# A change to a kernel

A Trainium2 kernel in raw Bass. Each change is traced through the code before it is run; then its result is given, and at the end why.

## The kernel

This version passes the check below. Parts that the changes do not touch are left out, as marked.

~~~python
import concourse.bass as bass
from concourse import mybir
from contextlib import ExitStack
F32 = mybir.dt.float32
F16 = mybir.dt.float16
BF16 = mybir.dt.bfloat16
I32 = mybir.dt.int32
U32 = mybir.dt.uint32
ALU = mybir.AluOpType
ACT = mybir.ActivationFunctionType
X_AXIS = mybir.AxisListType.X
P = 128
EPS = 1e-5
def gated_cross_attention_then_routed_ffn(nc, x, ctx_in, ind, g_attn, g_ffn, wq, wk, wv, wo,
                                          wr, br, w1, b1, w2, b2, out):
    B, NQ, D = x.shape
    KEYS = ctx_in.shape[1]
    HD = 64
    H = wq.shape[1] // HD
    NE, _, F = w1.shape
    DK = D // P
    FC = F // P
    PAIRS = H // 2
    HK = H * KEYS
    KC = -(-HK // P)
    HKP = KC * P
    T = B * NQ // P
    assert B == 2 and D == 256 and T == 16 and F == 1024 and NE == 8
    HPB = 512 // KEYS
    BANKS = [(h0, min(HPB, H - h0)) for h0 in range(0, H, HPB)]
    NB = len(BANKS)
    PPB = HPB // 2
    SC_A = 64.0
    SC_P = 1024.0
    SC_VW = 16.0
    SC_W1 = 64.0
    SC_W2 = 256.0
    NTOK = B * NQ
    CAP = NTOK + P
    NT = (NTOK + NE * (P - 1)) // P
    RW = D + 4
    PAD_ID = 4095.0
    rowbuf = nc.dram_tensor("rowbuf", (NE * CAP + P, RW), F32, kind="Internal").ap()
    vwbuf = nc.dram_tensor("vwbuf", (B, HK, D), F32, kind="Internal").ap()
    outf = out.rearrange("b n d -> (b n) d")
    ctx = ExitStack()
    with ctx:
        def sb(name, shape, dt):
            return ctx.enter_context(nc.sbuf_tensor(name, shape, dt))
        def sem(name):
            return ctx.enter_context(nc.semaphore(name))
        WE = 2 * F
        WALL = sb("WALL", [P, NE, 4, WE], F16)
        wflat = WALL[:, :, :, :].rearrange("p e q n -> p (e q n)")
        EXP = 4 * WE
        def early(expert, n, off=0):
            a = expert * EXP + 2 * off
            return wflat[:, a:a + 2 * n].bitcast(F32)
# ... lines 59 to 77 left out
        stage = sb("stage", [P, 2, WE], F32)
        vwf = stage[0:KEYS, :, :].rearrange("p r (h d) -> p r h d", d=D)
        row = sb("row", [P, 2, RW], F32)
        ident = sb("ident", [P, P], F32)
        upper = sb("upper", [P, P], BF16)
        ones = sb("ones", [P, P], BF16)
        wr_s = sb("wr_s", [P, DK, NE], F32)
# ... lines 85 to 94 left out
        mv2 = sb("mv2", [P, 2], F32)
        ve2 = sb("ve2", [P, 1], F32)
        mx = sb("mx", [P, H], F32)
        nb = sb("nb", [P, H], F32)
        z = sb("z", [P, 2, H], F32)
        rz = sb("rz", [P, 2, H], F32)
        sc8 = sb("sc8", [P, NE], F32)
        top8 = sb("top8", [P, NE], F32)
        idx8 = sb("idx8", [P, NE], U32)
        idxf = sb("idxf", [P, 1], F32)
        iota8 = sb("iota8", [P, NE], F32)
        onehot = sb("onehot", [P, NE], BF16)
        seen = sb("seen", [P, NE], BF16)
        junk8 = sb("junk8", [P, NE], F32)
        rank = sb("rank", [P, 1], F32)
        pos = sb("pos", [P, 2, 1], I32)
# ... lines 111 to 126 left out
        sc1 = ctx.enter_context(nc.sbuf_tensor("padrow", [P, RW], F32))
        inner = ExitStack()
        def sbi(name, shape, dt):
            return inner.enter_context(nc.sbuf_tensor(name, shape, dt))
# ... lines 131 to 136 left out
        xr = sbi("xr", [P, 2, D], F32)
        xn2 = sbi("xn2", [P, D], F32)
        xt2 = sbi("xt2", [P, DK, P], F32)
        ctx_s = sbi("ctx_s", [KEYS, B, D], F32)
        ctxT = sbi("ctxT", [P, DK, B * KEYS], F32)
        inner.close()
        inner = ExitStack()
        b2t = sbi("b2t", [P, NE, D], F32)
        ra = sbi("ra", [P, 2, RW], F32)
        rb = sbi("rb", [P, 2, RW], F32)
        xnf = sbi("xnf", [P, 2, D], F32)
        fxh = sbi("fxh", [P, 2, DK, P], F16)
        fxl = sbi("fxl", [P, 2, DK, P], F16)
        hid = sbi("hid", [P, 2, FC, P], F32)
        hh = sbi("hh", [P, 2, FC, P], F16)
        hl = sbi("hl", [P, 2, FC, P], F16)
        yt = sbi("yt", [P, D], F32)
        yo = sbi("yo", [P, 2, D], F32)
        inner.close()
        ps = [ctx.enter_context(nc.psum_tensor(f"ps{i}", [P, 512], F32)) for i in range(8)]
        S = ps[0:NB]
        PT = ps[3:6]
        O = ps[6]
        R = ps[7]
        RT, RS, RP = R[:, 0:D], R[:, D:D + NE], R[:, D + NE:D + 2 * NE]
        CPB = 4
        PTB = [(c0, min(CPB, KC - c0)) for c0 in range(0, KC, CPB)]
        ld_ctx, ld_wk, ld_wv, ld_wq, ld_wo = (sem(n) for n in ("ld_ctx", "ld_wk", "ld_wv", "ld_wq", "ld_wo"))
        ld_x = [sem("ld_x0"), sem("ld_x1")]
        ld_small = sem("ld_small")
        ld_b1 = sem("ld_b1")
        consts = sem("consts")
        passed = sem("passed")
        const_id = sem("const_id")
        bd_zero = sem("bd_zero")
        filled = sem("filled")
        act_out = sem("act_out")
        dve_out = sem("dve_out")
        gate_ok = sem("gate_ok")
        vsc_ok = sem("vsc_ok")
        ln1_st = sem("ln1_st")
        ln1_mv = sem("ln1_mv")
        ln1_ve = sem("ln1_ve")
# ... lines 180 to 185 left out
        s_sc = sem("s_sc")
        s_mx = sem("s_mx")
        s_nb = sem("s_nb")
# ... lines 189 to 195 left out
        s_pv = sem("s_pv")
        s_x2 = sem("s_x2")
        s_bs = sem("s_bs")
        s_ag = sem("s_ag")
        s_ve = sem("s_ve")
        s_rs = sem("s_rs")
        s_nr = sem("s_nr")
        s_xn = sem("s_xn")
        s_t2 = sem("s_t2")
        s_tc = sem("s_tc")
        s_ro = sem("s_ro")
        s_sb = sem("s_sb")
        s_tp = sem("s_tp")
        s_ix = sem("s_ix")
        s_if = sem("s_if")
        s_oh = sem("s_oh")
        s_px = sem("s_px")
        s_rk = sem("s_rk")
        s_po = sem("s_po")
        s_ct = sem("s_ct")
        sct = [sem("sct0"), sem("sct1")]
        ld_xr = [sem("ld_xr0"), sem("ld_xr1")]
        ld_st = [sem("ld_st0"), sem("ld_st1")]
        s_wh = sem("s_wh")
        s_wl = sem("s_wl")
# ... lines 221 to 242 left out
        NCONSTS = 13
        def wait(eng, s, v):
            if not isinstance(v, int) or v > 0:
                eng.wait_ge(s, v)
        def wait_apart(eng, s, v):
            wait(eng, s, v)
            eng.sem_inc(passed, 1)
        LAG = 5
        PEEL = 6
        def steps(eng, body):
            for s in range(PEEL):
                body(s, s % 2)
            with eng.Fori(PEEL // 2, T // 2) as q:
                body(2 * q, 0)
                body(2 * q + 1, 1)
            for s in range(T, T + LAG):
                body(s, s % 2)
        def has(s, lag):
            return not isinstance(s, int) or 0 <= s - lag < T
        FLAG = 4
        FPEEL = 6
        def fsteps(eng, body):
            for s in range(FPEEL):
                body(s, s % 2)
            with eng.Fori(FPEEL // 2, NT // 2) as q:
                body(2 * q, 0)
                body(2 * q + 1, 1)
            for s in range(NT - NT % 2, NT + FLAG):
                body(s, s % 2)
        def fhas(s, lag):
            return not isinstance(s, int) or 0 <= s - lag < NT
        WLAG = 4
        NP = 2 * NE
        def has_piece(s):
            return not isinstance(s, int) or 0 <= s - WLAG < NP
        fills = [("ctxT", 0, "D")]
# ... lines 279 to 298 left out
        def emptied(eng, n):
            who, v = released[n]
            eng.wait_ge(act_out if who == "A" else dve_out, v)
        def all_emptied(eng, kind):
            for who in "AD":
                v = max([released[n][1] for n in of_kind[kind] if released[n][0] == who], default=0)
                if v:
                    eng.wait_ge(act_out if who == "A" else dve_out, v)
        @block.sync
        def _(sp):
# ... lines 309 to 336 left out
            def body(s, par):
                if has(s, 3):
                    t = s - 3
                    wait(sp, s_x2, t - 1)
                    bt = 1 - par
                    if isinstance(s, int):
                        src = x[bt, (t // 2) * P:(t // 2 + 1) * P, :]
                    else:
                        src = x[bt, bass.ds((t - bt) * (P // 2), P), :]
                    sp.dma_start(xr[:, 1 - par, :], src).then_inc(ld_xr[1 - par], 16)
                if has_piece(s + 1):
                    p = s + 1 - WLAG
                    pp = 1 - par
                    wait(sp, s_wh, p - 1)
                    wait(sp, s_wl, p - 1)
                    if isinstance(s, int):
                        w1e, w2e = w1[p // 2], w2[p // 2]
                    else:
                        w1e = w1.rearrange("e d f -> (e d) f")[bass.ds((p - pp) * (D // 2), D), :]
                        w2e = w2.rearrange("e f d -> (e f) d")[bass.ds((p - pp) * (F // 2), F), :]
                    if pp == 0:
                        sp.dma_start(stage[:, 0, :].rearrange("p (k n) -> p k n", k=DK),
                                     w1e.rearrange("(k p) n -> p k n", p=P)).then_inc(ld_st[0], 16)
                    else:
                        sp.dma_start(stage[:, 1, :].rearrange("p (c d) -> p c d", c=FC),
                                     w2e.rearrange("(c p) d -> p c d", p=P)).then_inc(ld_st[1], 16)
            steps(sp, body)
            sp.wait_ge(s_pv, T)
            sp.wait_ge(s_ro, T)
            sp.dma_start(b2t[:, :, :].rearrange("p e d -> p (e d)"),
                         b2.rearrange("e d -> (e d)").unsqueeze(0).to_broadcast([P, NE * D])).then_inc(ld_b2, 16)
            sp.wait_ge(pad0, 1)
            sp.wait_ge(tabs_ok, 1)
            sp.dma_start(rowbuf[NE * CAP:NE * CAP + P, :], sc1[:, :]).then_inc(padded, 16)
            with sp.Fori(0, NE) as e:
                r = sp.value_load(ptab[0:1, bass.ds(e, 1)], min_val=0, max_val=NE * CAP)
                sp.dma_start(rowbuf[bass.ds(r, P), :], sc1[:, :]).then_inc(padded, 16)
            sp.wait_ge(padded, 16 * (NE + 1))
            for i in range(2):
                sp.wait_ge(sct[i], 16 * T // 2)
            def fbody(s, par):
                if fhas(s, 0):
                    wait(sp, f_xn, s - 1)
                    r = sp.value_load(rtab[0:1, bass.ds(s, 1)], min_val=0, max_val=NE * CAP)
                    sp.dma_start(ra[:, par, :], rowbuf[bass.ds(r, P), :]).then_inc(ld_ra[par], 16)
                if fhas(s, 3):
                    t = s - 3
                    wait(sp, f_yo, t - 1)
                    wait(sp, f_id, t - 1)
                    r = sp.value_load(rtab[0:1, bass.ds(t, 1)], min_val=0, max_val=NE * CAP)
                    sp.dma_start(rb[:, 1 - par, :], rowbuf[bass.ds(r, P), :]).then_inc(ld_rb[1 - par], 16)
            fsteps(sp, fbody)
        @block.gpsimd
        def _(pool):
            pool.memset(ident[:, :], 0.0).then_inc(const_id, 1)
            pool.memset(upper[:, :], 1.0).then_inc(const_id, 1)
            pool.memset(incl[:, :, :], 1.0).then_inc(const_id, 1)
            pool.wait_ge(const_id, 3)
# ... lines 395 to 398 left out
            pool.affine_select(out=incl[:, :, :], in_=incl[:, :, :], compare_op=ALU.is_ge, fill=0.0,
                               base=0, pattern=[[1, NE], [-1, NE]], channel_multiplier=0).then_inc(consts, 1)
            pool.memset(ones[:, :], 1.0).then_inc(consts, 1)
            pool.memset(seen[:, :], 0.0).then_inc(consts, 1)
            pool.memset(nhalf[:, :], -0.5).then_inc(consts, 1)
            iota = lambda dst, pattern, base, cm: pool.iota(
                dst, pattern, base=base, channel_multiplier=cm,
                allow_small_or_imprecise_dtypes=True).then_inc(consts, 1)
            iota(iota8[:, :], [[1, NE]], 0, 0)
            iota(k128[:, :, :], [[0, NE], [P, T]], 0, 0)
            iota(jrow[:, :, :], [[1, NT], [0, NE]], 0, 0)
            iota(ecap[:, :], [[CAP, NE]], 0, 0)
            for r in range(2):
                iota(row[:, r, D + 2:D + 3], [[0, 1]], r * NQ - P, 1)
            pool.memset(row[:, :, D + 3:D + 4], 0.0).then_inc(consts, 1)
            pool.memset(sc1[:, :], 0.0).then_inc(const_id, 1)
            pool.wait_ge(const_id, 4)
# ... lines 416 to 422 left out
            def body(s, par):
                if has(s, 4):
                    pool.wait_ge(s_ve, s - 4 + 1)
                    pool.tensor_tensor(row[:, par, D:D + 1], ve2[:, :], nhalf[:, 0:1], ALU.pow).then_inc(s_rs, 1)
                if has(s, 1):
                    pool.wait_ge(s_rz, s - 1 + 1)
                    pv = probs[:, 1 - par, 0:HK].rearrange("p (h k) -> p h k", h=H)
                    pool.tensor_tensor(pv, pv, rz[:, 1 - par, :].unsqueeze(2).to_broadcast([P, H, KEYS]),
                                       ALU.mult).then_inc(s_nm, 1)
                if has(s, 5):
                    wait_apart(pool, s_po, s - 5 + 1)
                    pool.indirect_dma_start(rowbuf[:, :], bass.IndirectOffsetOnAxis(pos[:, 1 - par, :], 0),
                                            row[:, 1 - par, :], None).then_inc(sct[1 - par], 16)
            steps(pool, body)
            def fbody(s, par):
                if fhas(s, 2):
                    t = s - 2
                    pool.wait_ge(f_hh, t + 1)
                    wait(pool, f_y, t - 1)
                    pool.tensor_tensor(hl[:, par, :, :], hid[:, par, :, :], hh[:, par, :, :],
                                       ALU.subtract).then_inc(f_hl, 1)
                if fhas(s, 4):
                    pool.wait_ge(f_id, s - 4 + 1)
                    pool.wait_ge(f_yo, s - 4 + 1)
                    pool.sem_inc(passed, 1)
                    pool.indirect_dma_start(outf[:, :], bass.IndirectOffsetOnAxis(ids[:, par, :], 0),
                                            yo[:, par, :], None, bounds_check=NTOK - 1,
                                            oob_is_err=False).then_inc(f_sc[par], 16)
            fsteps(pool, fbody)
            for i in range(2):
                pool.wait_ge(f_sc[i], 16 * ((NT + 1 - i) // 2))
        @block.scalar
        def _(act):
            act.dma_start(gates[:, 0:1], g_attn.unsqueeze(0).to_broadcast([P, 1])).then_inc(ld_small, 16)
            act.dma_start(gates[:, 1:2], g_ffn.unsqueeze(0).to_broadcast([P, 1])).then_inc(ld_small, 16)
            with nc.allow_non_contiguous_dma(reason="154 values, keys on partitions"):
                act.dma_start(indT[:, :], ind.rearrange("b k -> k b")).then_inc(ld_small, 16)
            act.dma_start(wr_s[:, :, :], wr.rearrange("(k p) e -> p k e", p=P)).then_inc(ld_small, 16)
            act.dma_start(br_b[:, :], br.unsqueeze(0).to_broadcast([P, NE])).then_inc(ld_small, 16)
            act.dma_start(b1r[:, :], b1.rearrange("e (c p) -> (e c) p", p=P)).then_inc(ld_b1, 16)
            act.wait_ge(ld_small, 80)
            act.activation(gates[:, 2:4], gates[:, 0:2], ACT.Tanh).then_inc(gate_ok, 1)
            for n, (kind, arg, who) in enumerate(fills):
# ... lines 466 to 472 left out
                elif kind == "a":
                    b, k, g = arg
                    h0, nh = BANKS[g]
                    act.wait_ge(filled, n + 1)
                    act.activation(ah[:, b, k, h0 * KEYS:(h0 + nh) * KEYS], bank[:, 0:nh * KEYS],
                                   ACT.Copy, scale=SC_A / HD ** 0.5).then_inc(hi_done, 1)
                elif kind == "x":
                    act.wait_ge(filled, n + 1)
                    act.activation(xth[:, :, 2 * arg * P:(2 * arg + 2) * P],
                                   bank[:, :].rearrange("p (k m) -> p k m", k=DK), ACT.Copy).then_inc(hi_done, 1)
                elif kind == "vw" and who == "A":
                    b, i = arg
                    half = i // (PAIRS // 2)
                    if b:
                        act.wait_ge(vw_st[half], 16 * b)
                    act.wait_ge(filled, n + 1)
                    act.wait_ge(vsc_ok, 1)
                    j = 2 * (i % (PAIRS // 2))
                    act.activation(vwf[:, half, j:j + 2, :].rearrange("p h d -> p (h d)"), bank[0:KEYS, :],
                                   ACT.Copy, scale=vsc[:, b:b + 1]).then_inc(act_out, 1)
            for b in range(B):
                act.wait_ge(vw_ld[b], 32)
                act.activation(vwh[:, b, :, :], vwp[b], ACT.Copy).then_inc(vw_hi, 1)
            def body(s, par):
                if has(s, 0):
                    act.wait_ge(s_nb, s + 1)
                    wait(act, s_pt, NB * (s - 1))
                    wait(act, s_rz, s - 1)
                    for g, (h0, nh) in enumerate(BANKS):
                        for h in range(h0, h0 + nh):
                            ins = act.activation(probs[:, par, h * KEYS:(h + 1) * KEYS],
                                                 S[g][:, (h - h0) * KEYS:(h - h0 + 1) * KEYS], ACT.Exp,
                                                 bias=nb[:, h:h + 1], scale=1.0 / SC_A,
                                                 accum_out=z[:, par, h:h + 1])
                        ins.then_inc(s_ex, 1)
                if has(s, 2):
                    t = s - 2
                    wait(act, s_pv, t - 1)
                    for g, (c0, n) in enumerate(PTB):
                        act.wait_ge(s_pt, NB * t + g + 1)
                        act.activation(pth[:, par, c0:c0 + n, :].rearrange("p c m -> p (c m)"),
                                       PT[g][:, 0:n * P], ACT.Copy, scale=SC_P).then_inc(s_ph, 1)
                if has(s, 4):
                    act.wait_ge(s_t2, s - 4 + 1)
                    wait(act, s_ro, s - 4)
                    act.activation(xt2[:, :, :].rearrange("p k m -> p (k m)"), RT, ACT.Copy).then_inc(s_tc, 1)
                if has_piece(s):
                    p = s - WLAG
                    if isinstance(s, int) and s >= T:
                        act.wait_ge(s_sc, NB * T)
                        act.wait_ge(s_pt, NB * min(T, s - 1))
                    act.wait_ge(ld_st[par], 16 * ((p - par) // 2 + 1) if isinstance(s, int)
                                else (p - par) * 8 + 16)
                    dst = wflat[:, bass.ds((p - par) * (EXP // 2) + par * 2 * WE, WE)]
                    act.activation(dst, stage[:, par, :], ACT.Copy, scale=(SC_W1, SC_W2)[par]).then_inc(s_wh, 1)
            steps(act, body)
            def fbody(s, par):
                if fhas(s, 1):
                    t = s - 1
                    act.wait_ge(f_xt, t + 1)
                    wait(act, f_h, 2 * (t - 1))
                    act.activation(fxh[:, 1 - par, :, :].rearrange("p k m -> p (k m)"), ps[1 - par][:, 0:D],
                                   ACT.Copy).then_inc(f_xh, 1)
                if fhas(s, 2):
                    t = s - 2
                    e = act.value_load(etab[0:1, bass.ds(t, 1)], min_val=0, max_val=NE - 1)
                    wait(act, f_hl, t - 1)
                    for g in range(2):
                        act.wait_ge(f_h, 2 * t + g + 1)
# ... lines 542 to 549 left out
        def _(pe):
            pe.wait_ge(consts, NCONSTS)
            for n, (kind, arg, who) in enumerate(fills):
# ... lines 553 to 598 left out
                elif kind == "vw":
# ... lines 600 to 603 left out
                    for j in range(2):
                        ins = pe.matmul(bank[0:KEYS, j * D:(j + 1) * D], vbd[:, a, b, j, :], wo_s[:, a, :],
                                        start=True, stop=True)
                ins.then_inc(filled, 1)
            for n in range(len(fills) - 8, len(fills)):
                emptied(pe, n)
            def body(s, par):
                if has(s, 0):
                    xs = bass.ds(s * P, P)
                    for g, (h0, nh) in enumerate(BANKS):
                        cols = slice(h0 * KEYS, (h0 + nh) * KEYS)
                        wait(pe, s_ex, NB * (s - 1) + g + 1)
                        for k in range(DK):
                            for i, (l, r) in enumerate(((xth, ah), (xth, al), (xtl, ah))):
                                ins = pe.matmul(S[g][:, 0:nh * KEYS], l[:, k, xs], r[:, par, k, cols],
                                                start=(k == 0 and i == 0), stop=(k == DK - 1 and i == 2))
                        ins.then_inc(s_sc, 1)
                if has(s, 5):
                    t = s - 5
                    pe.wait_ge(s_oh, t + 1)
                    pe.matmul(RP, upper[:, :], onehot[:, :], start=True, stop=False)
                    pe.matmul(RP, ones[:, :], seen[:, :], start=False, stop=True).then_inc(s_px, 1)
                if has(s, 2):
                    t = s - 2
                    pe.wait_ge(s_nm, t + 1)
                    for g, (c0, n) in enumerate(PTB):
                        wait(pe, s_pl, NB * (t - 1) + g + 1)
                        for i in range(n):
                            c = c0 + i
                            ins = pe.transpose(PT[g][:, i * P:(i + 1) * P], probs[:, par, c * P:(c + 1) * P],
                                               ident[:, :])
                        ins.then_inc(s_pt, 1)
                if has(s, 4):
                    t = s - 4
                    pe.wait_ge(s_xn, t + 1)
                    wait(pe, s_rk, t)
                    for k in range(DK):
                        ins = pe.transpose(R[:, k * P:(k + 1) * P], xn2[:, k * P:(k + 1) * P], ident[:, :])
                    ins.then_inc(s_t2, 1)
                if has(s, 3):
                    t = s - 3
                    wait(pe, s_x2, t)
                    pb = 1 - par
                    for g, (c0, n) in enumerate(PTB):
                        pe.wait_ge(s_pl, NB * t + g + 1)
                        for c in range(c0, c0 + n):
                            for i, (l, r) in enumerate(((pth, vwh), (pth, vwl), (ptl, vwh))):
                                ins = pe.matmul(O[:, 0:D], l[:, pb, c, :], r[:, pb, c, :],
                                                start=(c == 0 and i == 0), stop=(c == KC - 1 and i == 2))
                    ins.then_inc(s_pv, 1)
                if has(s, 4):
                    t = s - 4
                    pe.wait_ge(s_tc, t + 1)
                    for k in range(DK):
                        ins = pe.matmul(RS, xt2[:, k, :], wr_s[:, k, :], start=(k == 0), stop=(k == DK - 1))
                    ins.then_inc(s_ro, 1)
            steps(pe, body)
            pe.wait_ge(s_ct, T)
            pe.matmul(RP, ones[:, :], seen[:, :], start=True, stop=True).then_inc(n_ok, 1)
            pe.wait_ge(tabs_ok, 1)
            def fbody(s, par):
                if fhas(s, 1):
                    t = s - 1
                    pe.wait_ge(f_xn, t + 1)
                    wait(pe, f_xl, t - 1)
                    for k in range(DK):
                        ins = pe.transpose(ps[1 - par][:, k * P:(k + 1) * P], xnf[:, 1 - par, k * P:(k + 1) * P],
                                           ident[:, :])
                    ins.then_inc(f_xt, 1)
                if fhas(s, 2):
                    t = s - 2
                    e = pe.value_load(etab[0:1, bass.ds(t, 1)], min_val=0, max_val=NE - 1)
                    pe.wait_ge(f_xl, t + 1)
                    wait(pe, f_ge, 2 * (t - 1))
                    for c in range(FC):
                        hb = ps[2 + 2 * par + c // (FC // 2)]
                        dst = hb[:, (c % (FC // 2)) * P:(c % (FC // 2) + 1) * P]
                        for k in range(DK):
                            for i, (q, r) in enumerate(((0, fxh), (0, fxl), (1, fxh))):
                                ins = pe.matmul(dst, wflat[:, bass.ds(e * EXP + (q * WE + k * F + c * P), P)],
                                                r[:, par, k, :],
# ... lines 685 to 687 left out
                if fhas(s, 3):
# ... lines 689 to 691 left out
                    pe.wait_ge(f_hl, t + 1)
                    wait(pe, f_yo, t - 1)
                    for c in range(FC):
                        for i, (l, q) in enumerate(((hh, 2), (hh, 3), (hl, 2))):
# ... lines 696 to 701 left out
        def _(dve):
# ... lines 703 to 747 left out
            for i in range(2):
                dve.wait_ge(ld_x[i], 32)
                for t in range(i * T // 2, (i + 1) * T // 2):
                    wait(dve, ln1_mv, t)
                    dve.bn_stats(bst[:, :], xall[:, t, :]).then_inc(ln1_st, 1)
                    dve.wait_ge(ln1_st, t + 1)
                    dve.bn_aggr(mv[:, t, :], bst[:, :]).then_inc(ln1_mv, 1)
                h = slice(i * T // 2, (i + 1) * T // 2)
                dve.wait_ge(ln1_mv, (i + 1) * T // 2)
                dve.tensor_scalar(rstd1[:, h], mv[:, h, 1], EPS, None, ALU.add).then_inc(ln1_ve, 1)
            dve.wait_ge(gate_ok, 1)
            dve.tensor_scalar(vsc[:, :], indT[:, :], gates[0:KEYS, 2:3], SC_VW, ALU.mult, ALU.mult)\
                .then_inc(vsc_ok, 1)
            dve.wait_ge(vsc_ok, 1)
            for n in of_kind["a"]:
                evacuate(n)
            for t in range(T):
                dve.wait_ge(ln1_rs, 1 + t // (T // 2))
                dve.tensor_scalar(xn[:, t, :], xall[:, t, :], mv[:, t, 0:1], rstd1[:, t:t + 1],
                                  ALU.subtract, ALU.mult).then_inc(ln1_xn, 1)
            for n in range(of_kind["x"][0], len(fills)):
                evacuate(n)
            pad = HK - (KC - 1) * P
            assert pad // 32 * 32 <= pad
            dve.wait_ge(ln1_xn, T)
            for r in range(2):
                dve.memset(probs[:, r, HK:HKP], 0.0).then_inc(ids_ok, 1)
            for b in range(B):
                dve.wait_ge(vw_ld[b], 32)
                dve.wait_ge(vw_hi, b + 1)
                dve.tensor_tensor(vwl[:, b, :, :], vwp[b], vwh[:, b, :, :], ALU.subtract).then_inc(vw_lo, 1)
            def body(s, par):
                if has(s, 5):
                    t = s - 5
                    dve.wait_ge(s_ro, t + 1)
                    dve.tensor_tensor(sc8[:, :], RS, br_b[:, :], ALU.add).then_inc(s_sb, 1)
                    wait_apart(dve, s_sb, t + 1)
                    dve.max(top8[:, :], sc8[:, :]).then_inc(s_tp, 1)
                    wait_apart(dve, s_tp, t + 1)
                    dve.max_index(idx8[:, :], top8[:, :], sc8[:, :]).then_inc(s_ix, 1)
                    dve.wait_ge(s_ix, t + 1)
                    dve.tensor_copy(idxf[:, :], idx8[:, 0:1]).then_inc(s_if, 1)
                    dve.wait_ge(s_if, t + 1)
                    dve.tensor_scalar(onehot[:, :], iota8[:, :], idxf[:, 0:1], None, ALU.is_equal)\
                        .then_inc(s_oh, 1)
                if has(s, 4):
                    t = s - 4
                    dve.wait_ge(s_pv, t + 1)
                    dve.wait_ge(ld_xr[par], (t - par) * 8 + 16)
                    wait(dve, sct[par], (t - par) * 8)
                    dve.scalar_tensor_tensor(row[:, par, 0:D], O[:, 0:D], 1.0 / (SC_P * SC_VW), xr[:, par, :],
                                             ALU.mult, ALU.add).then_inc(s_x2, 1)
                    dve.tensor_scalar(row[:, par, D + 2:D + 3], row[:, par, D + 2:D + 3], float(P), None,
                                      ALU.add).then_inc(ids_ok, 1)
                    dve.wait_ge(s_x2, t + 1)
                    dve.bn_stats(bst[:, :], row[:, par, 0:D]).then_inc(s_bs, 1)
                    wait_apart(dve, s_bs, t + 1)
                    dve.bn_aggr(mv2[:, :], bst[:, :]).then_inc(s_ag, 1)
                    dve.wait_ge(s_ag, t + 1)
                    dve.tensor_scalar(ve2[:, :], mv2[:, 1:2], EPS, None, ALU.add).then_inc(s_ve, 1)
                if has(s, 0):
                    for g, (h0, nh) in enumerate(BANKS):
                        dve.wait_ge(s_sc, NB * s + g + 1)
                        ins = dve.tensor_reduce(mx[:, h0:h0 + nh],
                                                S[g][:, 0:nh * KEYS].rearrange("p (h k) -> p h k", k=KEYS),
                                                X_AXIS, ALU.max)
                    ins.then_inc(s_mx, 1)
                    dve.wait_ge(s_mx, s + 1)
                    dve.tensor_scalar(nb[:, :], mx[:, :], -1.0 / SC_A, None, ALU.mult).then_inc(s_nb, 1)
                if has(s, 4):
                    t = s - 4
                    dve.wait_ge(s_rs, t + 1)
                    dve.scalar_tensor_tensor(row[:, par, D + 1:D + 2], mv2[:, 0:1], -1.0, row[:, par, D:D + 1],
                                             ALU.mult, ALU.mult).then_inc(s_nr, 1)
                    wait(dve, s_t2, t)
                    dve.wait_ge(s_nr, t + 1)
                    dve.tensor_scalar(xn2[:, :], row[:, par, 0:D], row[:, par, D:D + 1], row[:, par, D + 1:D + 2],
                                      ALU.mult, ALU.add).then_inc(s_xn, 1)
                if has(s, 5):
                    t = s - 5
                    dve.wait_ge(s_px, t + 1)
                    dve.tensor_tensor_reduce(junk8[:, :], onehot[:, :], RP, 1.0, 0.0, ALU.mult, ALU.add,
                                             rank[:, :]).then_inc(s_rk, 1)
                    dve.tensor_tensor(seen[:, :], seen[:, :], onehot[:, :], ALU.add).then_inc(s_ct, 1)
                    dve.wait_ge(s_rk, t + 1)
                    dve.scalar_tensor_tensor(pos[:, 1 - par, :], idxf[:, :], float(CAP), rank[:, :],
                                             ALU.mult, ALU.add).then_inc(s_po, 1)
                if has(s, 1):
                    t = s - 1
                    dve.wait_ge(s_ex, NB * (t + 1))
                    dve.reciprocal(rz[:, 1 - par, :], z[:, 1 - par, :]).then_inc(s_rz, 1)
                if has(s, 2):
                    t = s - 2
                    for g, (c0, n) in enumerate(PTB):
                        dve.wait_ge(s_ph, NB * t + g + 1)
                        dve.scalar_tensor_tensor(ptl[:, par, c0:c0 + n, :].rearrange("p c m -> p (c m)"),
                                                 PT[g][:, 0:n * P], SC_P,
                                                 pth[:, par, c0:c0 + n, :].rearrange("p c m -> p (c m)"),
                                                 ALU.mult, ALU.subtract).then_inc(s_pl, 1)
                if has_piece(s):
                    p = s - WLAG
                    dve.wait_ge(s_wh, p + 1)
                    a = (p - par) * (EXP // 2) + par * 2 * WE
                    dve.scalar_tensor_tensor(wflat[:, bass.ds(a + WE, WE)], stage[:, par, :],
                                             (SC_W1, SC_W2)[par], wflat[:, bass.ds(a, WE)],
                                             ALU.mult, ALU.subtract).then_inc(s_wl, 1)
            steps(dve, body)
            tabn = [0]
            def link(ins):
                tabn[0] += 1
                ins.then_inc(tab, 1)
                dve.wait_ge(tab, tabn[0])
            dve.wait_ge(n_ok, 1)
            v = lambda t, a, b: t[:, 0:a * b].rearrange("p (a b) -> p a b", a=a)
            link(dve.tensor_tensor(v(tA, NE, T), RP.unsqueeze(2).to_broadcast([P, NE, T]), k128[:, :, :],
                                   ALU.is_gt))
            dve.tensor_tensor(ptab[:, :], RP, ecap[:, :], ALU.add)
            link(dve.tensor_reduce(nt_e[:, :], v(tA, NE, T), X_AXIS, ALU.add))
            link(dve.tensor_tensor(v(tA, NE, NE), nt_e[:, :].unsqueeze(1).to_broadcast([P, NE, NE]),
                                   incl[:, :, :], ALU.mult))
            link(dve.tensor_reduce(cum_e[:, :], v(tA, NE, NE), X_AXIS, ALU.add))
            link(dve.tensor_tensor(v(tA, NT, NE), cum_e[:, :].unsqueeze(1).to_broadcast([P, NT, NE]),
                                   jrow[:, :, :], ALU.is_le))
            dve.tensor_reduce(ej[:, :], v(tA, NT, NE), X_AXIS, ALU.add)
            link(dve.tensor_tensor(v(tB, NT, NE), v(tA, NT, NE),
                                   nt_e[:, :].unsqueeze(1).to_broadcast([P, NT, NE]), ALU.mult))
            link(dve.tensor_reduce(sj[:, :], v(tB, NT, NE), X_AXIS, ALU.add))
            dve.tensor_scalar(vj[:, :], ej[:, :], float(NE), float(P), ALU.is_lt, ALU.mult)
            link(dve.tensor_tensor(kj[:, :], jrow[:, :, 0], sj[:, :], ALU.subtract))
            link(dve.tensor_tensor(kj[:, :], kj[:, :], vj[:, :], ALU.mult))
            dve.tensor_scalar(etab[:, :], ej[:, :], float(NE - 1), None, ALU.min)
            link(dve.scalar_tensor_tensor(rtab[:, :], ej[:, :], float(CAP), kj[:, :], ALU.mult, ALU.add))
            dve.memset(junk8[:, 0:1], 0.0).then_inc(tabs_ok, 1)
            def fbody(s, par):
                if fhas(s, 0):
                    wait(dve, f_xt, s - 1)
                    dve.wait_ge(ld_ra[par], (s - par) * 8 + 16)
                    dve.tensor_scalar(xnf[:, par, :], ra[:, par, 0:D], ra[:, par, D:D + 1], ra[:, par, D + 1:D + 2],
                                      ALU.mult, ALU.add).then_inc(f_xn, 1)
                if fhas(s, 4):
                    t = s - 4
                    e = dve.value_load(etab[0:1, bass.ds(t, 1)], min_val=0, max_val=NE - 1)
                    dve.wait_ge(f_y, t + 1)
                    if isinstance(s, int) and t == 0:
                        dve.wait_ge(ld_b2, 16)
                    wait(dve, f_yo, t)
                    dve.scalar_tensor_tensor(yt[:, :], ps[6 + par][:, 0:D], 1.0 / SC_W2,
                                             b2t[:, :, :].rearrange("p e d -> p (e d)")[:, bass.ds(e * D, D)],
                                             ALU.mult, ALU.add).then_inc(f_t1, 1)
                    dve.wait_ge(ld_rb[par], (t - par) * 8 + 16)
                    wait(dve, f_sc[par], (t - par) * 8)
                    dve.tensor_copy(ids[:, par, :], rb[:, par, D + 2:D + 3]).then_inc(f_id, 1)
                    dve.wait_ge(f_t1, t + 1)
                    dve.scalar_tensor_tensor(yo[:, par, :], yt[:, :], gates[:, 3:4], rb[:, par, 0:D],
                                             ALU.mult, ALU.add).then_inc(f_yo, 1)
                if fhas(s, 1):
                    t = s - 1
                    dve.wait_ge(f_xh, t + 1)
                    dve.tensor_tensor(fxl[:, 1 - par, :, :].rearrange("p k m -> p (k m)"), ps[1 - par][:, 0:D],
                                      fxh[:, 1 - par, :, :].rearrange("p k m -> p (k m)"),
                                      ALU.subtract).then_inc(f_xl, 1)
                if fhas(s, 2):
                    t = s - 2
                    dve.wait_ge(f_ge, 2 * (t + 1))
                    wait(dve, f_y, t - 1)
                    dve.tensor_copy(hh[:, par, :, :], hid[:, par, :, :]).then_inc(f_hh, 1)
            fsteps(dve, fbody)
_INS = ['x', 'ctx_1024', 'fside_BxS2_0', 'g_xattn', 'g_ffn', 'L0_xattn_Wq', 'L0_xattn_Wk', 'L0_xattn_Wv',
        'L0_xattn_Wo', 'L0_ffn_wr', 'L0_ffn_br', 'L0_ffn_w1', 'L0_ffn_b1', 'L0_ffn_w2', 'L0_ffn_b2']
_OUTS = [((2, 1024, 256), 'float32')]
def kernel(**inputs):
# ... lines 919 to 924 left out
    for name in _INS:
        a = _np.ascontiguousarray(inputs[name])
        arrays[f"in_{name}_dram"] = a
        args.append(nc.dram_tensor(f"in_{name}_dram", a.shape, _mybir.dt.from_np(a.dtype), kind="ExternalInput").ap())
    for i, (shape, dtype) in enumerate(_OUTS):
        dt = _mybir.dt.from_np(_np.dtype(dtype))
        args.append(nc.dram_tensor(f"out_{i}_dram", shape, dt, kind="ExternalOutput").ap())
# ... lines 932 to 936 left out
~~~

## The check

Each version is built for the chip and then run in the instruction-level simulator with its race detector on. The run must end, and the outputs must be finite and agree with the reference within bounds. A version can fail by a data race, a semaphore race, a deadlock, NaN or inf, wrong values, a read of memory that it has not written, or a refusal by the build. The simulator fills memory that was never written with NaN and refuses most reads of bytes that still belong to an earlier tile.

## Change 1, to the kernel above

~~~diff
--- before.py
+++ after.py
@@ -495,10 +495,10 @@
                 act.activation(vwh[:, b, :, :], vwp[b], ACT.Copy).then_inc(vw_hi, 1)
             def body(s, par):
                 if has(s, 0):
-                    act.wait_ge(s_nb, s + 1)
                     wait(act, s_pt, NB * (s - 1))
                     wait(act, s_rz, s - 1)
                     for g, (h0, nh) in enumerate(BANKS):
+                        act.wait_ge(s_nb, NB * s + g + 1)
                         for h in range(h0, h0 + nh):
                             ins = act.activation(probs[:, par, h * KEYS:(h + 1) * KEYS],
                                                  S[g][:, (h - h0) * KEYS:(h - h0 + 1) * KEYS], ACT.Exp,
@@ -620,9 +620,11 @@
                         ins.then_inc(s_sc, 1)
                 if has(s, 5):
                     t = s - 5
-                    pe.wait_ge(s_oh, t + 1)
-                    pe.matmul(RP, upper[:, :], onehot[:, :], start=True, stop=False)
-                    pe.matmul(RP, ones[:, :], seen[:, :], start=False, stop=True).then_inc(s_px, 1)
+                    pe.wait_ge(s_tc, t + 1)
+                    wait(pe, s_sb, t)
+                    for k in range(DK):
+                        ins = pe.matmul(RS, xt2[:, k, :], wr_s[:, k, :], start=(k == 0), stop=(k == DK - 1))
+                    ins.then_inc(s_ro, 1)
                 if has(s, 2):
                     t = s - 2
                     pe.wait_ge(s_nm, t + 1)
@@ -633,13 +635,6 @@
                             ins = pe.transpose(PT[g][:, i * P:(i + 1) * P], probs[:, par, c * P:(c + 1) * P],
                                                ident[:, :])
                         ins.then_inc(s_pt, 1)
-                if has(s, 4):
-                    t = s - 4
-                    pe.wait_ge(s_xn, t + 1)
-                    wait(pe, s_rk, t)
-                    for k in range(DK):
-                        ins = pe.transpose(R[:, k * P:(k + 1) * P], xn2[:, k * P:(k + 1) * P], ident[:, :])
-                    ins.then_inc(s_t2, 1)
                 if has(s, 3):
                     t = s - 3
                     wait(pe, s_x2, t)
@@ -651,12 +646,18 @@
                                 ins = pe.matmul(O[:, 0:D], l[:, pb, c, :], r[:, pb, c, :],
                                                 start=(c == 0 and i == 0), stop=(c == KC - 1 and i == 2))
                     ins.then_inc(s_pv, 1)
+                if has(s, 5):
+                    t = s - 5
+                    pe.wait_ge(s_oh, t + 1)
+                    wait(pe, s_rk, t)
+                    pe.matmul(RP, upper[:, :], onehot[:, :], start=True, stop=False)
+                    pe.matmul(RP, ones[:, :], seen[:, :], start=False, stop=True).then_inc(s_px, 1)
                 if has(s, 4):
                     t = s - 4
-                    pe.wait_ge(s_tc, t + 1)
+                    pe.wait_ge(s_xn, t + 1)
                     for k in range(DK):
-                        ins = pe.matmul(RS, xt2[:, k, :], wr_s[:, k, :], start=(k == 0), stop=(k == DK - 1))
-                    ins.then_inc(s_ro, 1)
+                        ins = pe.transpose(R[:, k * P:(k + 1) * P], xn2[:, k * P:(k + 1) * P], ident[:, :])
+                    ins.then_inc(s_t2, 1)
             steps(pe, body)
             pe.wait_ge(s_ct, T)
             pe.matmul(RP, ones[:, :], seen[:, :], start=True, stop=True).then_inc(n_ok, 1)
@@ -777,65 +778,76 @@
                 dve.wait_ge(vw_hi, b + 1)
                 dve.tensor_tensor(vwl[:, b, :, :], vwp[b], vwh[:, b, :, :], ALU.subtract).then_inc(vw_lo, 1)
             def body(s, par):
+                if has(s, 0):
+                    for g, (h0, nh) in enumerate(BANKS):
+                        dve.wait_ge(s_sc, NB * s + g + 1)
+                        dve.tensor_reduce(mx[:, h0:h0 + nh],
+                                          S[g][:, 0:nh * KEYS].rearrange("p (h k) -> p h k", k=KEYS),
+                                          X_AXIS, ALU.max).then_inc(s_mx, 1)
+                        dve.wait_ge(s_mx, NB * s + g + 1)
+                        dve.tensor_scalar(nb[:, h0:h0 + nh], mx[:, h0:h0 + nh], -1.0 / SC_A, None, ALU.mult)\
+                            .then_inc(s_nb, 1)
+                t4, t5 = s - 4, s - 5
                 if has(s, 5):
-                    t = s - 5
-                    dve.wait_ge(s_ro, t + 1)
+                    dve.wait_ge(s_ro, t5 + 1)
                     dve.tensor_tensor(sc8[:, :], RS, br_b[:, :], ALU.add).then_inc(s_sb, 1)
-                    wait_apart(dve, s_sb, t + 1)
-                    dve.max(top8[:, :], sc8[:, :]).then_inc(s_tp, 1)
-                    wait_apart(dve, s_tp, t + 1)
-                    dve.max_index(idx8[:, :], top8[:, :], sc8[:, :]).then_inc(s_ix, 1)
-                    dve.wait_ge(s_ix, t + 1)
-                    dve.tensor_copy(idxf[:, :], idx8[:, 0:1]).then_inc(s_if, 1)
-                    dve.wait_ge(s_if, t + 1)
-                    dve.tensor_scalar(onehot[:, :], iota8[:, :], idxf[:, 0:1], None, ALU.is_equal)\
-                        .then_inc(s_oh, 1)
                 if has(s, 4):
-                    t = s - 4
-                    dve.wait_ge(s_pv, t + 1)
-                    dve.wait_ge(ld_xr[par], (t - par) * 8 + 16)
-                    wait(dve, sct[par], (t - par) * 8)
+                    dve.wait_ge(s_pv, t4 + 1)
+                    dve.wait_ge(ld_xr[par], (t4 - par) * 8 + 16)
+                    wait(dve, sct[par], (t4 - par) * 8)
                     dve.scalar_tensor_tensor(row[:, par, 0:D], O[:, 0:D], 1.0 / (SC_P * SC_VW), xr[:, par, :],
                                              ALU.mult, ALU.add).then_inc(s_x2, 1)
                     dve.tensor_scalar(row[:, par, D + 2:D + 3], row[:, par, D + 2:D + 3], float(P), None,
                                       ALU.add).then_inc(ids_ok, 1)
-                    dve.wait_ge(s_x2, t + 1)
+                if has(s, 5):
+                    wait_apart(dve, s_sb, t5 + 1)
+                    dve.max(top8[:, :], sc8[:, :]).then_inc(s_tp, 1)
+                if has(s, 4):
+                    dve.wait_ge(s_x2, t4 + 1)
                     dve.bn_stats(bst[:, :], row[:, par, 0:D]).then_inc(s_bs, 1)
-                    wait_apart(dve, s_bs, t + 1)
+                if has(s, 5):
+                    wait_apart(dve, s_tp, t5 + 1)
+                    dve.max_index(idx8[:, :], top8[:, :], sc8[:, :]).then_inc(s_ix, 1)
+                if has(s, 4):
+                    wait_apart(dve, s_bs, t4 + 1)
                     dve.bn_aggr(mv2[:, :], bst[:, :]).then_inc(s_ag, 1)
-                    dve.wait_ge(s_ag, t + 1)
+                if has(s, 5):
+                    dve.wait_ge(s_ix, t5 + 1)
+                    dve.tensor_copy(idxf[:, :], idx8[:, 0:1]).then_inc(s_if, 1)
+                if has(s, 4):
+                    dve.wait_ge(s_ag, t4 + 1)
                     dve.tensor_scalar(ve2[:, :], mv2[:, 1:2], EPS, None, ALU.add).then_inc(s_ve, 1)
-                if has(s, 0):
-                    for g, (h0, nh) in enumerate(BANKS):
-                        dve.wait_ge(s_sc, NB * s + g + 1)
-                        ins = dve.tensor_reduce(mx[:, h0:h0 + nh],
-                                                S[g][:, 0:nh * KEYS].rearrange("p (h k) -> p h k", k=KEYS),
-                                                X_AXIS, ALU.max)
-                    ins.then_inc(s_mx, 1)
-                    dve.wait_ge(s_mx, s + 1)
-                    dve.tensor_scalar(nb[:, :], mx[:, :], -1.0 / SC_A, None, ALU.mult).then_inc(s_nb, 1)
-                if has(s, 4):
-                    t = s - 4
-                    dve.wait_ge(s_rs, t + 1)
-                    dve.scalar_tensor_tensor(row[:, par, D + 1:D + 2], mv2[:, 0:1], -1.0, row[:, par, D:D + 1],
-                                             ALU.mult, ALU.mult).then_inc(s_nr, 1)
-                    wait(dve, s_t2, t)
-                    dve.wait_ge(s_nr, t + 1)
-                    dve.tensor_scalar(xn2[:, :], row[:, par, 0:D], row[:, par, D:D + 1], row[:, par, D + 1:D + 2],
-                                      ALU.mult, ALU.add).then_inc(s_xn, 1)
                 if has(s, 5):
-                    t = s - 5
-                    dve.wait_ge(s_px, t + 1)
-                    dve.tensor_tensor_reduce(junk8[:, :], onehot[:, :], RP, 1.0, 0.0, ALU.mult, ALU.add,
-                                             rank[:, :]).then_inc(s_rk, 1)
-                    dve.tensor_tensor(seen[:, :], seen[:, :], onehot[:, :], ALU.add).then_inc(s_ct, 1)
-                    dve.wait_ge(s_rk, t + 1)
-                    dve.scalar_tensor_tensor(pos[:, 1 - par, :], idxf[:, :], float(CAP), rank[:, :],
-                                             ALU.mult, ALU.add).then_inc(s_po, 1)
+                    dve.wait_ge(s_if, t5 + 1)
+                    dve.tensor_scalar(onehot[:, :], iota8[:, :], idxf[:, 0:1], None, ALU.is_equal)\
+                        .then_inc(s_oh, 1)
                 if has(s, 1):
                     t = s - 1
                     dve.wait_ge(s_ex, NB * (t + 1))
                     dve.reciprocal(rz[:, 1 - par, :], z[:, 1 - par, :]).then_inc(s_rz, 1)
+                if has(s, 4):
+                    dve.wait_ge(s_rs, t4 + 1)
+                    dve.scalar_tensor_tensor(row[:, par, D + 1:D + 2], mv2[:, 0:1], -1.0, row[:, par, D:D + 1],
+                                             ALU.mult, ALU.mult).then_inc(s_nr, 1)
+                    wait(dve, s_t2, t4)
+                    dve.wait_ge(s_nr, t4 + 1)
+                    dve.tensor_scalar(xn2[:, :], row[:, par, 0:D], row[:, par, D:D + 1], row[:, par, D + 1:D + 2],
+                                      ALU.mult, ALU.add).then_inc(s_xn, 1)
+                if has_piece(s - 1):
+                    p, pp = s - 1 - WLAG, 1 - par
+                    dve.wait_ge(s_wh, p + 1)
+                    a = (p - pp) * (EXP // 2) + pp * 2 * WE
+                    dve.scalar_tensor_tensor(wflat[:, bass.ds(a + WE, WE)], stage[:, pp, :],
+                                             (SC_W1, SC_W2)[pp], wflat[:, bass.ds(a, WE)],
+                                             ALU.mult, ALU.subtract).then_inc(s_wl, 1)
+                if has(s, 5):
+                    dve.wait_ge(s_px, t5 + 1)
+                    dve.tensor_tensor_reduce(junk8[:, :], onehot[:, :], RP, 1.0, 0.0, ALU.mult, ALU.add,
+                                             rank[:, :]).then_inc(s_rk, 1)
+                    dve.tensor_tensor(seen[:, :], seen[:, :], onehot[:, :], ALU.add).then_inc(s_ct, 1)
+                    dve.wait_ge(s_rk, t5 + 1)
+                    dve.scalar_tensor_tensor(pos[:, 1 - par, :], idxf[:, :], float(CAP), rank[:, :],
+                                             ALU.mult, ALU.add).then_inc(s_po, 1)
                 if has(s, 2):
                     t = s - 2
                     for g, (c0, n) in enumerate(PTB):
@@ -844,13 +856,6 @@
                                                  PT[g][:, 0:n * P], SC_P,
                                                  pth[:, par, c0:c0 + n, :].rearrange("p c m -> p (c m)"),
                                                  ALU.mult, ALU.subtract).then_inc(s_pl, 1)
-                if has_piece(s):
-                    p = s - WLAG
-                    dve.wait_ge(s_wh, p + 1)
-                    a = (p - par) * (EXP // 2) + par * 2 * WE
-                    dve.scalar_tensor_tensor(wflat[:, bass.ds(a + WE, WE)], stage[:, par, :],
-                                             (SC_W1, SC_W2)[par], wflat[:, bass.ds(a, WE)],
-                                             ALU.mult, ALU.subtract).then_inc(s_wl, 1)
             steps(dve, body)
             tabn = [0]
             def link(ins):
~~~

### Trace

1. Hunks in order.
 - ACT `body`: one `s_nb >= s + 1` becomes `s_nb >= NB * s + g + 1` inside the bank loop (S banks, nb).
 - PE hunk 1: the RP pair (onehot, seen, `s_px`) is replaced by the RS router matmul at lag 5, under `s_tc` and `s_sb` (bank R = ps[7]).
 - PE hunk 2: the `xn2` transposes into R, with `wait(pe, s_rk, t)`, leave the middle of the step.
 - PE hunk 3: RP goes after PV with `s_oh` and `s_rk >= s-5`; the transposes go last under `s_xn` only; the RS block leaves lag 4.
 - DVE: the step is reordered. Reduce and `nb` become per bank and first, lags 5 and 4 are interleaved, the weight piece runs one step later, and the RP read comes after `s_xn` and the piece.

2. Score counts. DVE per step does `.then_inc(s_mx, 1)` and `.then_inc(s_nb, 1)` once per bank. Step 0 gives `s_nb` 1, 2 against ACT's waits 1, 2; step 6 gives 13, 14 with NB = 2; step 15 gives 31, 32. Does ACT still read `nb` when DVE rewrites it? DVE first waits `s_sc >= NB*s+g+1`, and PE issues that only after `s_ex >= NB*(s-1)+g+1`, the last exp of the same bank. DVE also finishes its read of S[g] before `s_nb` for g, so DVE and ACT take each S bank in turn.

3. Weight piece at `has_piece(s - 1)`. It is active for s-5 in 0..15, so s = 5..20. At s = 5, par 1, pp 0, p = 0, a = 0. At s = 6, p = 1, pp 1, a = 0 + 2*WE. At s = 20, p = 15, pp 1, a = 14*(EXP//2) + 2*WE. `steps` runs through s = 20, so all 16 pieces are emitted. SP at step s loads p = s-3 after `s_wl >= s-4`, meaning pieces up to s-5, which DVE does in step s. The stage slot is protected, since both readers of p-2 are counted.

4. Is there a cycle? PE step s: RS for s-5 needs `s_tc` from ACT step s-1, which needs the transposes at the end of PE step s-1. DVE `s_ro >= s-4` is met by that RS. DVE `s_pv >= s-3` is met by PV of tile s-4, in PE step s-1. PE's PV of tile s-3 waits `s_x2 >= s-3`, which DVE's x2 of tile s-4 gives before it needs `s_px`. `s_oh` precedes the DVE wait on `s_px`. `s_rs` comes from the pool after `s_ve`, and the pool's later `s_rz` comes from the reciprocal, which DVE now issues before its `s_rs` wait. Last trip: s = 20 has only t5 = 15, with `s_tc >= 16` from ACT step 19. The chain advances each step; no loop closes.

5. Small buffers. `onehot` for tile t5 is rewritten after DVE has waited `s_px` of the tile before. `xt2` is rewritten by ACT after `s_ro >= s-4`, which covers the matmuls of tile s-5. `xn2` is rewritten under `s_t2 >= t4`. Each vector read-after-write keeps a wait: sc8 by `s_sb`, top8 by `s_tp`, idx8 by `s_ix`, idxf by `s_if`, mv2 by `s_ag`, rank by `s_rk`. The Trainium skill's VectorE page warns of stale reads even on one engine, and every one of these waits is present.

6. Bank R. `RT, RS, RP = R[:, 0:D], R[:, D:D + NE], R[:, D + NE:D + 2 * NE]`: RT is bytes 0..1023, RS 1024..1055, RP 1056..1087, all in the one 2 KiB bank ps[7], on all partitions. The Trainium skill's PSUM page says that two different engines touching one bank and quadrant at once collide, disjoint columns and read against read included, so bytes being disjoint is not enough.

7. How the old code ordered this bank: RP, `s_px`, DVE's read and `s_rk`; PE's transposes waited `s_rk >= t` with t = s-4, covering RP tiles to s-5; then ACT's copy and `s_tc`; then RS and `s_ro`; then DVE's sc8 read, which precedes `s_oh` and the next RP. A full chain: each user of the bank waits for the former one.

8. The new chain at s = 5 (t5 = 0, t4 = 1). PE: RS(0) gives `s_ro` 1; DVE reads RS and later gives `s_oh` 1; PE writes RP(0) under `s_oh >= 1`, `s_rk >= 0`, and gives `s_px` 1. PE then waits only `pe.wait_ge(s_xn, t + 1)`, that is 2, and runs two transposes into R[:, 0:256].
 DVE: xn2 for tile 1 gives `s_xn` 2; then comes the piece with p = 0; only then `dve.wait_ge(s_px, t5 + 1)` and `tensor_tensor_reduce(junk8, onehot, RP, ...)`, giving `s_rk` 1.
 Does anything hold the transposes until `s_rk` is 1? `s_xn` is raised before the RP read in DVE program order, so it says nothing of it. `s_tc` at this step covers tile 0 only. The `s_rk` wait stands before RP and asks for tile t5-1. Nothing orders the PE write of bank 7 against the DVE read of bank 7.

9. Its neighbours. ACT in step 5 copies RT(1) after `s_t2 >= 2` and `s_ro >= 1`; neither follows `s_rk` 1, so ACT's read also stands unordered against DVE's RP read. At s = 6 PE's RS(1) waits `s_tc >= 2` and `s_sb >= 1`; `s_sb` 1 came early in DVE step 5, so it too may meet the RP(0) read. In a middle trip, s = 10, the transposes of tile 6 need `s_xn >= 7` while RP(5) is read after that increment; the same gap. At s = 19 the transposes of tile 15 against RP(14) repeat it. At s = 20 no transposes follow, and the tail's RP matmul waits `s_ct` = 16, raised after the last RP read.

10. Could the data itself be hurt? The transposes with their start clear only has_written bits in the bank; RP's accumulation group has stopped, so its values remain. The bytes are disjoint, so finite values would come out where no collision in time occurs. The piece sits between `s_xn` and the read and delays the read, but a delay is not an order.

11. Weighing. Counts, parity, stage reuse and progress hold. The fault is the loss of the `s_rk` wait ahead of the transposes, leaving PE's write and ACT's read of bank ps[7] concurrent with DVE's RP read from s = 5 on. The check counts a PSUM bank conflict as a data race, so that is the forecast; the only doubt is whether the detector goes by bank or by bytes and time.

Verdict before the run: it fails with a data race (chance of passing: 14 in 100).

### Result

The version failed with a data race.

~~~text
PsumBankConflict: PSUM bank conflict (core 0): DVE READ(ps7) and the earlier PE WRITE(ps7) both use PSUM bank 7, partitions 0-31, and nothing orders them: the earlier instruction is PE instruction #395 and engine DVE is only synchronized with PE instructions through #393.
Prior Instruction I-2311 :  PE Matmult out=[dt.float32@ps7_set+128:[[512, 128], [1, 128]]] in=[dt.float32@ident_set:[[128, 128], [1, 128]], dt.float32@xn2_set+128:[[256, 128], [1, 128]]] start_tensor_calc=True stop_tensor_calc=True is_transpose=True tile_size=(128, 128) tile_position=(0, 0)  update:S[s_t2]++1
Current Instruction I-6632 : DVE TENSOR_TENSOR_REDUCE wait:S[s_px]>=1 out=[dt.float32@junk8_set:[[8, 128], [1, 8]], dt.float32@rank_set:[[1, 128], [1, 1]]] in=[dt.bfloat16@onehot_set:[[8, 128], [1, 8]], dt.float32@ps7_set+264:[[512, 128], [1, 8]], 0, 1] isa_opcode=174 verify=True op_name=TENSOR_TENSOR_REDUCE rd1_en=True subdim=0 shape=CustomDveShape.TTSS imm2=0.0 row=1 perf_max=0 stateful=False 
~~~

## Trying a fix

Step 8 found this: PE #395 is the `ps7_set+128` transpose, and DVE, synchronized only through #393 by `s_px>=1`, reads RP at `ps7_set+264`. The repair holds the transposes for that read; waiting `s_rk` there also orders step 9's ACT copy and next RS.

~~~diff
--- before.py
+++ after.py
@@ -656,4 +656,5 @@
                     t = s - 4
                     pe.wait_ge(s_xn, t + 1)
+                    wait(pe, s_rk, t)
                     for k in range(DK):
                         ins = pe.transpose(R[:, k * P:(k + 1) * P], xn2[:, k * P:(k + 1) * P], ident[:, :])
~~~

With t = s - 4, the wait covers RP tiles through s - 5. ACT's copy follows via `s_t2`, and the next RS via `s_tc`. The new risk is a cycle, but PE gives `s_px` before this wait, and DVE needs only the previous step's `s_t2` and piece p = s - 5 before its RP read. At s = 4 the wait is empty; at s = 20 no transpose runs. A race hidden elsewhere by the first failure remains the main doubt. Chance of passing: 91 in 100.

The patched version passed the check.

The pass confirms that the wait ahead of the transposes closes the bank conflict; the patched version was not run on a chip. The patch cures the fault and gives up overlap: PE's transposes wait out DVE's RP read, and the `s_rk` wait before RP is redundant. "DVE needs only" is false: DVE also waits `s_sc`, `s_ro`, `s_pv`, `s_ex` and `s_rs`. DVE's RP read placed ahead of `s_xn` would serve too.

## Why change 1 failed

The deciding rule, in the message and the Trainium skill's PSUM page, is that two engines on one bank and quadrant need an order. In the passing kernel `wait(pe, s_rk, t)` stood before the transposes; the change moved it before RP. By that page a chip would be harmed whenever the two overlap in time: error 1004, and mostly wrong data in the colliding read. Not run on a chip.

The trace in hindsight. The forecast was right, by the reported cause; step 8 decided it.
Step 2 takes "NB = 2" as a guess: `wq.shape[1]` is not printed. The reason "154 values" with B = 2 gives KEYS = 77 and HPB = 6; with a full `vwf` of 2 × 8 heads there are three banks, and `PT = ps[3:6]` fits that. NB is then 3, and the step's counts are wrong: step 6 gives 19 to 21 and step 15 gives 46 to 48. Its argument does not depend on NB.
Step 4: "has only t5 = 15" leaves out piece 15, which DVE also does at s = 20, as step 3 says.
Step 5: the list under "Each vector read-after-write keeps a wait" leaves out `seen`, which is updated with `s_ct` and read a step later, with no DVE wait on `s_ct`. DVE's waits on later ops of its own, such as the one on `s_sb`, stand between.
The result settles step 11's doubt: the detector goes by bank. Step 9's further pairs (ACT's RT copy, RS) never reached a message; in the patched version both follow the transposes, and so the RP read.

To carry over. When a pipeline step is reordered around a shared PSUM bank, list each engine's accesses to that bank, disjoint columns included, and check in the new program order that any two accesses by different engines to one quadrant of it, two reads included, are ordered by a wait.
